# adaLN transformer block: projections, attention, top-expert routing and expert feed-forward

A Trainium2 kernel in raw Bass, and a series of changes to it. Each change is traced through the code, then its result is given.

The kernel runs as stages: `setup`, `project`, `attend`, `route` and `experts`, each with one program per engine inside an `nc.Block()`. `project` walks 16 tiles of 256 tokens and stores split q, k and v to DRAM scratch; `attend` walks 32 chunks of 128 tokens, with the output projection one chunk behind the scores and the second normalisation and router logits two chunks behind. Pool, Vector, ScalarE and TensorE pass work through counted semaphores such as `x_ready`, `var_ready` and `h_ready`, and `OwnOrder` makes an engine wait for its own earlier instructions. PSUM results pass through shared banks such as `rows_ps`, while `h` is a ring of `RING` = 3 slots that SP stores to DRAM. `experts` sorts rows by scatter, runs the shared and routed feed-forward tiles, and scatters the sums to the output.

## The inputs

The reference program's inputs, by name, type and shape:

~~~text
L0_attn_x: float32 [2, 2048, 256]
L0_attn_Wq: float32 [256, 256]
L0_attn_Wk: float32 [256, 256]
L0_attn_Wv: float32 [256, 256]
L0_attn_Wo: float32 [256, 256]
L0_ffn_w1s: float32 [256, 1024]
L0_ffn_w2s: float32 [256, 1024]
L0_ffn_w3s: float32 [1024, 256]
L0_ffn_W1: float32 [8, 256, 1024]
L0_ffn_W2: float32 [8, 256, 1024]
L0_ffn_W3: float32 [8, 1024, 256]
L0_ffn_Wg: float32 [256, 8]
L0_c: float32 [2, 256]
L0_wmod: float32 [256, 1536]
~~~

## The kernel

This version passes the check below. Parts that the changes do not touch are left out, as marked.

~~~python
import concourse.bass as bass
from concourse import mybir
from contextlib import ExitStack
F32 = mybir.dt.float32
F32R = mybir.dt.float32r
BF16 = mybir.dt.bfloat16
F16 = mybir.dt.float16
I32 = mybir.dt.int32
U32 = mybir.dt.uint32
ALU = mybir.AluOpType
ACT = mybir.ActivationFunctionType
AX = mybir.AxisListType
ds = bass.ds
P = 128
B, S, D = 2, 2048, 256
T = B * S
KD = D // P
H, HD = 16, 16
F = 1024
KF = F // P
E = 8
CHUNKS = T // P
TILE = 256
SUB = TILE // P
STEPS = T // TILE
TILES_MAX = T // TILE + E
SORTED = (TILES_MAX + 1) * TILE
XROW = D + 2
EPS = 1e-5
MASKED = -1e30
RING = 3
LOADS = 9
VROW = 50
VCOLS = 3 * HD + 1
PAIRS = H // 2
RSQRT_MAGIC = float(0x5F3759DF)
class OwnOrder:
    def __init__(self, eng, sem, passed=0):
        self.eng, self.sem, self.passed, self.n = eng, sem, passed, 0
    def __call__(self, ins):
        ins.then_inc(self.sem, 1)
        self.n += 1
    def wait(self):
        self.eng.wait_ge(self.sem, self.passed + self.n)
    def step(self, ins):
        self(ins)
        self.wait()
class Tensors:
    def __init__(self, nc, stack):
        self.nc, self.stack = nc, stack
    def sb(self, name, shape, dtype=F32):
        return self.stack.enter_context(self.nc.sbuf_tensor(name, shape, dtype))
    def ps(self, name, shape):
        return self.stack.enter_context(self.nc.psum_tensor(name, shape, F32))
    def sem(self, name):
        return self.stack.enter_context(self.nc.semaphore(name))
def rsqrt(nc, order, y, variance, v, t, g):
    n = y.shape[-1]
    order.step(nc.gpsimd.tensor_tensor(v, variance, g.eps[:, 0:n], ALU.add))
    order(nc.gpsimd.tensor_tensor(y, v, g.minus_half[:, 0:n], ALU.pow))
    order.step(nc.gpsimd.tensor_tensor(v, v, g.minus_half[:, 0:n], ALU.mult))
    for i in range(1):
        order.step(nc.gpsimd.tensor_tensor(t, y, y, ALU.mult))
        order.step(nc.gpsimd.tensor_tensor(t, t, v, ALU.mult))
        order.step(nc.gpsimd.tensor_tensor(t, t, g.three_halves[:, 0:n], ALU.add))
        last = nc.gpsimd.tensor_tensor(y, y, t, ALU.mult)
    return last
def apart(nc, g, cell=0):
    nc.vector.tensor_copy(g.scrap[:, cell:cell + 1], g.scrap[:, 1:2])
def setup(nc, g, dram):
    with ExitStack() as stack:
        t = Tensors(nc, stack)
        cond = t.sb("cond", [P, KD, B])
        cond_e = t.sb("cond_e", [P, KD, B])
        cond_silu = t.sb("cond_silu", [P, KD, B])
        cond_wide, wmod = g.cond_wide, g.wmod
        wqkv = t.sb("wqkv", [P, KD, 3 * D])
        zeros = g.zeros
        number = t.sb("number", [P, CHUNKS], I32)
# ... lines 80 to 85 left out
        with nc.Block() as block:
            @block.sync
            def _(sp):
# ... lines 89 to 100 left out
                sp.dma_start(dram["qk"].rearrange("a f t -> (a f) t")[:, 0:P].rearrange("(m p) t -> p m t", p=P),
                             zeros[:, 0:1, 0:P].broadcast_to([P, 8, P])).then_inc(pad_out, 16)
                sp.dma_start(dram["v"][0:P, :].rearrange("p (a b) -> p a b", a=2),
                             zeros[:, 0:2, 0:H * VROW // 4].rearrange("p a b -> p a b").bitcast(BF16)
# ... lines 105 to 151 left out
            def _(dve):
# ... lines 153 to 157 left out
                nc.vector.tensor_copy(
                    cond_wide[:], cond_silu[:].unsqueeze(3).broadcast_to([P, KD, B, P])).then_inc(silu_done, 1)
                dve.wait_ge(col_done, 1)
                cols = col_ps[:, 0:2 * KD * B].rearrange("p (s m b) -> p s m b", s=2, m=KD)
# ... lines 162 to 183 left out
def project(nc, g, dram):
    with ExitStack() as stack:
# ... lines 186 to 214 left out
        with nc.Block() as block:
# ... lines 216 to 220 left out
                def body(n, u, k, last):
                    if inside(last, 4):
                        sp.wait_ge(x_in[u], 16 * (k + 2))
                        load_tokens(sp, g, dram, n + 4, u)
                    sp.wait_ge(s["qk_split"], n + 3)
                    sp.dma_start(dram["qk"].rearrange("a (m p) t -> p (a m) t", p=P)[:, :, ds(n * TILE + P, TILE)],
                                 qk[:, u].rearrange("p a m t -> p (a m) t").bitcast(F32)).then_inc(qk_out[u], 16)
                    sp.wait_ge(s["v_split"], n + 3)
                    sp.dma_start(dram["v"][ds(n * TILE + P, TILE), :].rearrange("(s p) c -> p s c", p=P),
                                 v_rows[:, u].rearrange("p s h c -> p s (h c)")).then_inc(v_out[u], 16)
                    if last == STEPS - 2:
                        sp.wait_ge(g.pad_out, 32)
                        sp.wait_ge(qk_out[0], 16 * 2)
                        sp.wait_ge(v_out[0], 16 * 2)
                        load_chunk(sp, g, dram, 0, 0)
# ... lines 236 to 238 left out
            def _(pool):
# ... lines 240 to 247 left out
                def find_rstd(m, u, passed):
                    order = OwnOrder(pool, s["pool_own"], passed)
                    pool.wait_ge(s["var_ready"], m + 1)
                    rsqrt(nc, order, rstd[:, u], mean_var[:, u, :, 1], newv[:, u], newt[:, u],
                          g).then_inc(s["rstd_ready"], 1)
                    return order.n
                per = 0
                for m in range(3):
                    per = find_rstd(m, m % 2, m * per)
                def body(n, u, k, last):
                    if inside(last, 3):
                        find_rstd(n + 3, 1 - u, (n + 3) * per)
                    pool.wait_ge(s["v_1"], n + 1)
                    for c in range(SUB):
                        last_ins = nc.gpsimd.tensor_tensor(
                            v_rows[:, u, c, :, 2 * HD:3 * HD], v_rest[:, c].rearrange("p (h d) -> p h d", h=H),
                            v_rows[:, u, c, :, HD:2 * HD], ALU.subtract)
                    last_ins.then_inc(s["v_split"], 1)
                steps(pool, body)
            @block.scalar
            def _(act):
                def evacuate_h(m, u, batch):
                    act.wait_ge(s["h_transposed"], m + 1)
                    for kd in range(KD):
                        sc = g.scale_a[:].rearrange("p b m -> p (b m)")[:, ds(batch * KD + kd, 1)]
# ... lines 273 to 284 left out
                def body(n, u, k, last):
                    if inside(last, 1):
                        evacuate_h(n + 1, 1 - u, (n + 1) // (STEPS // B))
                    act.wait_ge(s["qk_done"], n + 1)
                    act.wait_ge(qk_out[u], 16 * (k + 1))
                    for half in range(2):
                        last_ins = nc.scalar.activation(
                            qk[:, u, 0, 2 * half:2 * half + 2].rearrange("p m t -> p (m t)"),
                            qk_ps[:, u, half], ACT.Copy)
                    last_ins.then_inc(s["qk_hi"], 1)
                    act.wait_ge(s["v_done"], n + 1)
                    act.wait_ge(v_out[u], 16 * (k + 1))
                    nc.scalar.activation(v_rows[:, u, :, :, 0:HD], v_ps[:, u].rearrange("p c (h d) -> p c h d", h=H),
                                         ACT.Copy).then_inc(s["v_0"], 1)
                steps(act, body)
            @block.vector
            def _(dve):
                def take_stats(m, u, k, passed):
                    order = OwnOrder(dve, s["dve_own"], passed)
                    dve.wait_ge(x_in[u], 16 * (k + 1))
                    apart(nc, g)
                    for c in range(SUB):
                        order(nc.vector.bn_stats(stats[:, u, c], g.x[:, ds(m * SUB + c, 1), 0:D].rearrange("p a d -> p (a d)")))
                    order.wait()
                    apart(nc, g, cell=2)
                    for c in range(SUB):
                        last_ins = nc.vector.bn_aggr(mean_var[:, u, c], stats[:, u, c])
                    last_ins.then_inc(s["var_ready"], 1)
                    return order.n
                def normalise(m, u):
                    dve.wait_ge(s["rstd_ready"], m + 1)
                    for c in range(SUB):
                        last_ins = nc.vector.tensor_scalar(
                            xn[:, u, c], g.x[:, ds(m * SUB + c, 1), 0:D].rearrange("p a d -> p (a d)"),
                            mean_var[:, u, c, 0:1], rstd[:, u, c:c + 1], ALU.subtract, ALU.mult)
                    last_ins.then_inc(s["xn_ready"], 1)
                def rest_of_h(m, u):
                    dve.wait_ge(s["hi_ready"], m + 1)
                    nc.vector.tensor_tensor(h_lo[:, u], h_t[:, u], h_hi[:, u].bitcast(F32),
                                            ALU.subtract).then_inc(s["lo_ready"], 1)
                per = take_stats(0, 0, 0, 0)
                take_stats(1, 1, 0, per)
# ... lines 327 to 330 left out
                def body(n, u, k, last):
                    if inside(last, 1):
                        rest_of_h(n + 1, 1 - u)
                    if inside(last, 2):
                        dve.wait_ge(s["h_transposed"], n + 1)
                        normalise(n + 2, u)
                    if inside(last, 3):
                        take_stats(n + 3, 1 - u, k + 1 + u, (n + 3) * per)
                    dve.wait_ge(s["qk_hi"], n + 1)
                    for half in range(2):
                        last_ins = nc.vector.tensor_tensor(
                            qk[:, u, 1, 2 * half:2 * half + 2].rearrange("p m t -> p (m t)"), qk_ps[:, u, half],
                            qk[:, u, 0, 2 * half:2 * half + 2].rearrange("p m t -> p (m t)").bitcast(F32), ALU.subtract)
                    last_ins.then_inc(s["qk_split"], 1)
                    dve.wait_ge(s["v_0"], n + 1)
                    dve.wait_ge(s["v_split"], n + 2)
                    nc.vector.tensor_tensor(
                        v_rest[:].rearrange("p c (h d) -> p c h d", h=H),
                        v_ps[:, u].rearrange("p c (h d) -> p c h d", h=H), v_rows[:, u, :, :, 0:HD],
                        ALU.subtract).then_inc(s["v_rest_ready"], 1)
                    dve.wait_ge(s["v_rest_ready"], n + 3)
                    nc.vector.tensor_copy(v_rows[:, u, :, :, HD:2 * HD],
                                          v_rest[:].rearrange("p c (h d) -> p c h d", h=H)).then_inc(s["v_1"], 1)
                steps(dve, body)
            @block.tensor
            def _(pe):
                def transpose_h(m, u):
                    pe.wait_ge(s["xn_ready"], m + 1)
                    for kd in range(KD):
                        for c in range(SUB):
                            last_ins = nc.tensor.transpose(h_ps[:, kd, c * P:(c + 1) * P],
                                                           xn[:, u, c, kd * P:(kd + 1) * P], g.ident[:])
                    last_ins.then_inc(s["h_transposed"], 1)
                pe.wait_ge(g.wmod_rest_in, 16)
                for b in range(B):
# ... lines 366 to 374 left out
                def body(n, u, k, last):
                    pe.wait_ge(s["lo_ready"], n + 1)
                    if inside(last, 1):
                        transpose_h(n + 1, 1 - u)
                    pe.wait_ge(s["qk_split"], n + 1)
                    for m in range(4):
                        products(nc, qk_ps[:, u, m // 2, (m % 2) * TILE:(m % 2 + 1) * TILE],
                                 [(g.wqkv_hi[:, kd, m * P:(m + 1) * P], g.wqkv_lo[:, kd, m * P:(m + 1) * P],
                                   h_hi[:, u, kd], h_lo[:, u, kd]) for kd in range(KD)], s["qk_done"] if m == 3 else None)
                    pe.wait_ge(s["v_rest_ready"], n + 1)
                    for c in range(SUB):
                        cols = slice(c * P, (c + 1) * P)
                        last_ins = products(nc, v_ps[:, u, c],
                                            [(h_hi[:, u, kd, cols], h_lo[:, u, kd, cols],
                                              g.wqkv_hi[:, kd, 2 * D:3 * D], g.wqkv_lo[:, kd, 2 * D:3 * D])
                                             for kd in range(KD)], None)
                    last_ins.then_inc(s["v_done"], 1)
# ... lines 392 to 410 left out
def attend(nc, g, dram):
    with ExitStack() as stack:
# ... lines 413 to 421 left out
        att = t.sb("att", [P, 2, PAIRS, HD])
        att_t = t.sb("att_t", [P, KD, P])
        gated = t.sb("gated", [P, D])
        stats = t.sb("stats2", [P, 6])
        mean_var = t.sb("mean_var2", [P, 2])
        newv = t.sb("newv2", [P, 1])
        rstd = t.sb("rstd2", [P, 1])
        newt = t.sb("newt2", [P, 1])
        xn = t.sb("xn2", [P, D])
        h_mul = t.sb("h_mul", [P, D])
        h = t.sb("h2", [P, RING, D])
        h_t = t.sb("h2_t", [P, KD, P])
        s_ps = t.ps("s_ps", [P, RING, 512])
        pt_ps = t.ps("pt_ps", [P, 2, 512])
        o_ps = t.ps("o_ps", [P, 2, 512])
        rows_ps = t.ps("rows_ps", [P, 512])
        h_out = [t.sem(f"h_out{r}") for r in range(RING)]
        zero_out, gates_own = t.sem("zero_out"), t.sem("gates_own")
        names = ("scored", "max_ready", "exp_done", "p_transposed", "hi_done", "lo_done", "pv_done", "o_used",
                 "att_ready", "att_transposed", "att_t_ready", "projected", "gated_ready", "x_ready", "var_ready",
                 "rstd_ready", "xn_ready", "h_ready", "h_transposed", "h_t_ready", "logits_done",
                 "logits_used", "stats_ready", "pool_own")
        s = {n: t.sem("a_" + n) for n in names}
        def chunks(body, eng):
            for c in range(2):
                body(c, c % RING, c // RING)
            with eng.Fori(0, (CHUNKS - 5) // RING) as k:
                for v in range(RING):
                    body(2 + v + RING * k, (2 + v) % RING, k + (2 + v) // RING)
            for c in range(CHUNKS - 3, CHUNKS + 2):
                body(c, c % RING, c // RING)
        def within(c, back=0, ahead=0):
            return not isinstance(c, int) or back <= c < CHUNKS + back - ahead
        def flat(a):
            return a.rearrange("p a d -> p (a d)")
        with nc.Block() as block:
            @block.sync
            def _(sp):
# ... lines 460 to 465 left out
                def pad(name, width, c):
                    rows = dram[name].rearrange("(a s p) d -> p a s d", p=P, s=SUB)
                    sp.dma_start(rows[:, :, c], g.zeros[:, c:c + 1, 0:width].broadcast_to(
                        [P, SORTED // TILE, width])).then_inc(zero_out, 16)
                def body(c, r, turn):
                    if within(c, back=2):
                        sp.wait_ge(s["h_ready"], c - 1)
                        sp.dma_start(dram["h_rows"][ds((c - 2) * P, P), :], h[:, (r + 1) % RING, :]
                                     ).then_inc(h_out[(r + 1) % RING], 16)
                    if within(c, ahead=RING):
                        sp.wait_ge(s["pv_done"], PAIRS * (c + 1) + 2)
                        load_chunk(sp, g, dram, c + RING, r)
                    if isinstance(c, int) and c < 2:
                        pad("h_sorted", D, c)
                    if isinstance(c, int) and CHUNKS - 3 <= c < CHUNKS - 1:
                        pad("x_sorted", XROW, c - (CHUNKS - 3))
                    if isinstance(c, int) and c == CHUNKS - 1:
                        load_weights(sp, g, dram["w1s"], dram["w2s"], dram["w3s"], g.shared_in)
                chunks(body, sp)
                for r in range(RING):
                    sp.wait_ge(h_out[r], 16 * ((CHUNKS - 1 - r) // RING + 2))
                sp.wait_ge(zero_out, 16 * 2 * SUB)
            @block.gpsimd
            def _(pool):
                for name, n in (("p_transposed", 2), ("pv_done", 2), ("o_used", 2), ("att_transposed", 1),
                                ("logits_used", 2)):
                    pool.sem_inc(s[name], n)
                for r in range(RING):
                    pool.sem_inc(h_out[r], 16)
                ROOT = 6
                OWN = ROOT + 1
                def body(c, r, turn):
                    if within(c, back=2):
                        order = OwnOrder(pool, s["pool_own"], OWN * (c - 2) + ROOT)
                        slot, its_turn = (r + 1) % RING, turn - (r < 2)
                        batch = (c - 2) // (CHUNKS // B)
                        pool.wait_ge(s["xn_ready"], c - 1)
                        order.step(nc.gpsimd.tensor_tensor(h_mul[:], xn[:], flat(g.scale_b[:, ds(batch, 1), :]),
                                                           ALU.mult))
                        pool.wait_ge(h_out[slot], 16 * (its_turn + 1))
                        nc.gpsimd.tensor_tensor(h[:, slot], h_mul[:], flat(g.shift_b[:, ds(batch, 1), :]),
                                                ALU.add).then_inc(s["h_ready"], 1)
                    if within(c, back=1):
                        x = flat(g.x[:, ds(c - 1, 1), 0:D])
                        pool.wait_ge(s["gated_ready"], c)
                        nc.gpsimd.tensor_tensor(x, x, gated[:], ALU.add).then_inc(s["x_ready"], 1)
                        order = OwnOrder(pool, s["pool_own"], OWN * (c - 1))
                        pool.wait_ge(s["var_ready"], c)
                        rsqrt(nc, order, rstd[:], mean_var[:, 1:2], newv[:], newt[:], g).then_inc(s["rstd_ready"], 1)
                chunks(body, pool)
            @block.scalar
            def _(act):
                def exps(n, p, r):
                    act.wait_ge(s["max_ready"], n + 1)
                    act.wait_ge(s["p_transposed"], n + 1)
                    for i in range(2):
                        ins = nc.scalar.activation(probs[:, p % 2, i], s_ps[:, r, i * 2 * P:(i + 1) * 2 * P],
                                                   ACT.Exp, bias=neg_max[:, r, i:i + 1])
                    ins.then_inc(s["exp_done"], 1)
                exps(0, 0, 0)
                def body(c, r, turn):
                    for p in range(PAIRS):
                        n = PAIRS * c + p
                        if within(c, ahead=(p == PAIRS - 1)):
                            exps(n + 1, p + 1, (PAIRS * r + p + 1) % RING)
                        if p == 3 and within(c, back=1):
                            act.wait_ge(s["att_transposed"], c + 1)
                            nc.scalar.activation(att_t[:].rearrange("p k t -> p (k t)"), rows_ps[:, 0:D],
                                                 ACT.Copy).then_inc(s["att_t_ready"], 1)
                        if p == 6 and within(c, back=2):
                            act.wait_ge(s["h_transposed"], c - 1)
                            nc.scalar.activation(h_t[:].rearrange("p k t -> p (k t)"), rows_ps[:, 0:D],
                                                 ACT.Copy).then_inc(s["h_t_ready"], 1)
                        if within(c):
                            act.wait_ge(s["p_transposed"], n + 3)
                            act.wait_ge(s["pv_done"], n + 1)
                            nc.scalar.activation(pt_hi[:, p % 2].rearrange("p a t -> p (a t)"), pt_ps[:, p % 2],
                                                 ACT.Copy).then_inc(s["hi_done"], 1)
                chunks(body, act)
            @block.vector
            def _(dve):
# ... lines 547 to 556 left out
                def divide(c, half):
# ... lines 558 to 560 left out
                    nc.vector.tensor_tensor(
                        att[:, half], att_raw[:, half], inverse[:, half].unsqueeze(2).broadcast_to([P, PAIRS, HD]),
                        ALU.mult).then_inc(s["att_ready"], 1)
                def gate(c):
                    dve.wait_ge(s["projected"], c)
                    nc.vector.tensor_tensor(gated[:], rows_ps[:, D:2 * D],
                                            flat(g.gate_a[:, ds((c - 1) // (CHUNKS // B), 1), :]),
                                            ALU.mult).then_inc(s["gated_ready"], 1)
                def statistics(c):
                    dve.wait_ge(s["x_ready"], c)
                    apart(nc, g)
                    nc.vector.bn_stats(stats[:], flat(g.x[:, ds(c - 1, 1), 0:D])).then_inc(s["stats_ready"], 1)
                def variance(c):
                    dve.wait_ge(s["stats_ready"], c)
                    apart(nc, g, cell=2)
                    nc.vector.bn_aggr(mean_var[:], stats[:]).then_inc(s["var_ready"], 1)
                def normalise(c):
                    dve.wait_ge(s["rstd_ready"], c - 1)
                    nc.vector.tensor_scalar(xn[:], flat(g.x[:, ds(c - 2, 1), 0:D]), mean_var[:, 0:1], rstd[:, 0:1],
                                            ALU.subtract, ALU.mult).then_inc(s["xn_ready"], 1)
                def keep_logits(c):
                    dve.wait_ge(s["logits_done"], c - 1)
                    nc.vector.tensor_copy(flat(g.logits[:, ds(c - 2, 1), :]), rows_ps[:, D:D + E]
                                          ).then_inc(s["logits_used"], 1)
                order = OwnOrder(dve, gates_own)
                for gate_rows in (g.gate_a, g.gate_b):
                    order.step(nc.vector.tensor_scalar(sign[:], gate_rows[:], 0.0, 2.0, ALU.is_ge, ALU.mult))
                    order.step(nc.vector.tensor_scalar(sign[:], sign[:], 1.0, None, ALU.subtract))
                    order.step(nc.vector.tensor_tensor(size[:], gate_rows[:], sign[:], ALU.mult))
# ... lines 590 to 594 left out
                def body(c, r, turn):
                    for p in range(PAIRS):
                        n = PAIRS * c + p
                        if within(c, ahead=(p >= PAIRS - 2)):
                            row_max(n + 2, (PAIRS * r + p + 2) % RING)
                        if within(c):
                            dve.wait_ge(s["hi_done"], n + 1)
                            nc.vector.tensor_tensor(pt_lo[:, p % 2].rearrange("p a t -> p (a t)"), pt_ps[:, p % 2],
                                                    pt_hi[:, p % 2].rearrange("p a t -> p (a t)"),
                                                    ALU.subtract).then_inc(s["lo_done"], 1)
                        if p == 0 and within(c, back=1):
                            sum_parts(c - 1, 1)
                        if p == 1 and within(c, back=1):
                            divide(c - 1, 1)
                        if p == 2 and within(c, back=2):
                            normalise(c)
                        if p == 4 and within(c, back=1):
                            gate(c)
                        if p == 5 and within(c, back=1):
                            statistics(c)
                        if p == 6 and within(c):
                            sum_parts(c, 0)
                        if p == 6 and within(c, back=1):
                            variance(c)
                        if p == 7 and within(c):
                            divide(c, 0)
                        if p == 7 and within(c, back=2):
                            keep_logits(c)
                chunks(body, dve)
            @block.tensor
            def _(pe):
                def which_mask(c):
                    per = CHUNKS // B
                    which = (c + per - 1) // per - c // per
                    return which if isinstance(which, int) else pe.snap(pe.to_reg(which), min_val=0, max_val=1)
                def scores(n, p, r, turn, mask, guard=True):
                    bank = (PAIRS * r + p) % RING
                    if p == 0:
                        pe.wait_ge(qkv_in[r], 16 * LOADS * (turn + 1))
                    if guard:
                        pe.wait_ge(s["exp_done"], n - 2)
# ... lines 636 to 677 left out
                def body(c, r, turn):
                    mask = which_mask(c) if within(c) else None
                    for p in range(PAIRS):
                        n = PAIRS * c + p
                        q = p + RING
                        if p == 4 and within(c, back=1):
                            pe.wait_ge(s["att_t_ready"], c)
                            multiply_rows(att_t, g.wo, D, "projected")
                        if p == 7 and within(c, back=2):
                            pe.wait_ge(s["h_t_ready"], c - 1)
                            multiply_rows(h_t, g.wg, E, "logits_done")
                        if q < PAIRS:
                            if within(c):
                                scores(n + RING, q, r, turn, mask)
                        elif within(c, ahead=1):
                            if q == PAIRS:
                                mask = which_mask(c + 1)
                            scores(n + RING, q - PAIRS, (r + 1) % RING, turn + (r + 1) // RING, mask)
                        if within(c, ahead=(p == PAIRS - 1)):
                            transpose_probs(n + 1, p + 1)
                        if p == 2 and within(c, back=1):
                            pe.wait_ge(s["att_ready"], 2 * c)
                            pe.wait_ge(s["logits_used"], c)
                            transpose_rows(att[:].rearrange("p a h d -> p (a h d)"), "att_transposed")
                        if p == 5 and within(c, back=2):
                            pe.wait_ge(s["h_ready"], c - 1)
                            if within(c, back=1):
                                pe.wait_ge(s["gated_ready"], c)
                            transpose_rows(h[:, (r + 1) % RING], "h_transposed")
                        if within(c):
                            weigh(c, n, p, r)
                chunks(body, pe)
def route(nc, g, dram):
    with ExitStack() as stack:
        t = Tensors(nc, stack)
        less_eight = t.sb("less_eight", [P, E])
        top = t.sb("top", [P, CHUNKS])
# ... lines 715 to 726 left out
        with nc.Block() as block:
            @block.sync
            def _(sp):
                load_rows(sp, g, dram, "h_rows", 0)
            @block.scalar
            def _(act):
                for i in range(3):
                    act.wait_ge(g.shared_in, 48)
                    cols = slice(i * KD * F, (i + 1) * KD * F)
                    nc.scalar.activation(g.w_hi[:, 0, cols], g.raw[:, cols], ACT.Copy).then_inc(hi_done, 1)
            @block.gpsimd
            def _(pool):
# ... lines 739 to 746 left out
                for i in range(1, 3):
                    pool.wait_ge(hi_done, i + 1)
                    cols = slice(i * KD * F, (i + 1) * KD * F)
                    nc.gpsimd.tensor_tensor(g.w_lo[:, 0, cols], g.raw[:, cols], g.w_hi[:, 0, cols].bitcast(F32),
                                            ALU.subtract).then_inc(lo_done, 1)
                pool.wait_ge(lo_done, 2)
            @block.vector
# ... lines 754 to 805 left out
            def _(pe):
# ... lines 807 to 809 left out
                nc.tensor.matmul(rank_ps[:, 0:CHUNKS * E], g.before[:], flat, start=True, stop=True)
                nc.tensor.matmul(count_ps[:, 0:CHUNKS * E], g.ones[:], flat, start=True, stop=True).then_inc(ranked, 1)
def load_rows(sp, g, dram, source, at):
    sp.dma_start(g.rows[:], dram[source][ds(at, TILE), :].rearrange("(s p) d -> p s d", p=P)
                 ).then_inc(g.rows_in, 16)
# ... lines 815 to 819 left out
PIECES = 8
PIECE = 3 * KD * F // PIECES
def experts(nc, g, dram):
    with ExitStack() as stack:
# ... lines 824 to 844 left out
        def tiles(eng, body, before=None):
# ... lines 846 to 848 left out
            body(STEPS - 1, 0, None, False, True)
            def expert(e, slot, more):
                first = eng.value_load(g.bounds[0:1, ds(e, 1)], min_val=STEPS, max_val=STEPS + TILES_MAX - 1)
                end = eng.value_load(g.bounds[0:1, ds(e + 1, 1)], min_val=STEPS + 1, max_val=STEPS + TILES_MAX)
# ... lines 853 to 866 left out
        with nc.Block() as block:
            @block.sync
            def _(sp):
                def body(i, slot, nxt, routed, last):
                    snap = (lambda v: v) if isinstance(i, int) else (lambda v: sp.snap(sp.to_reg(v)))
                    scattered = snap(SUB * 16 * (i + 1))
                    at = snap((i + 1 - STEPS if routed or last else i + 1) * TILE)
                    x_at = snap((i - STEPS) * TILE)
                    sp.wait_ge(s["h_transposed"], i + 1)
                    if not routed:
                        sp.wait_ge(s["scattered"], scattered)
                    load_rows(sp, g, dram, "h_sorted" if routed or last else "h_rows", at)
                    if routed:
                        sp.wait_ge(s["x_rows_free"], i)
                        sp.dma_start(x_rows[:], dram["x_sorted"][ds(x_at, TILE), :].rearrange(
                            "(s p) d -> p s d", p=P)).then_inc(s["x_in"], 16)
                tiles(sp, body)
                end = sp.value_load(g.bounds[0:1, E:E + 1], min_val=STEPS + E, max_val=STEPS + TILES_MAX)
                rows_all = sp.snap(sp.to_reg(16 * (end + 1)))
                sp.wait_ge(s["x_rows_free"], end)
                sp.wait_ge(s["rows_in"], rows_all)
                sp.sem_inc(s["all_stored"], 1)
            @block.gpsimd
            def _(pool):
                pool.sem_inc(s["mul_done"], 4)
                pool.sem_inc(s["y_used"], 1)
                pool.sem_inc(s["x_in"], 16 * STEPS)
                pool.sem_inc(s["gates_ready"], STEPS)
                load_next_weights(pool, 0)
                def apart_on_pool(cell):
                    return nc.gpsimd.tensor_tensor(g.scrap[:, cell:cell + 1], g.scrap[:, 1:2], g.scrap[:, 1:2], ALU.add)
                def scatter(name, index, rows, done):
                    for c in range(SUB):
                        nc.gpsimd.indirect_dma_start(
                            out=dram[name][:, :],
                            out_offset=bass.IndirectOffsetOnAxis(ap=index[:, c:c + 1], axis=0),
                            in_=rows[:, c, :], in_offset=None).then_inc(s[done], 16)
                def scatter_h(i):
                    if not (isinstance(i, int) and i == 0):
                        pool.wait_ge(s["scattered"], SUB * 16 * i)
                    pool.wait_ge(s["rows_in"], 16 * (i + 1))
                    apart_on_pool(2)
                    nc.gpsimd.tensor_copy(index_h[:], g.slots[:, ds(i * SUB, SUB)]).then_inc(s["index_h_ready"], 1)
                    pool.wait_ge(s["index_h_ready"], i + 1)
                    apart_on_pool(3)
                    scatter("h_sorted", index_h, rows, "scattered")
                def body(i, slot, nxt, routed, last):
                    if not routed and not last:
                        scatter_h(i + 1)
                    if nxt is not None:
                        for p in range(PIECES):
                            pool.wait_ge(s["hi_split"], PIECES * nxt + p + 1)
                            cols = slice(p * PIECE, (p + 1) * PIECE)
                            ins = nc.gpsimd.tensor_tensor(g.w_lo[:, 1 - slot, cols], g.raw[:, cols],
                                                          g.w_hi[:, 1 - slot, cols].bitcast(F32), ALU.subtract)
                        ins.then_inc(s["lo_split"], 1)
                    if not (isinstance(i, int) and i == 0):
                        pool.wait_ge(s["x_rows_free"], i)
                    pool.wait_ge(s["x_ready"], i + 1)
                    apart_on_pool(5)
                    where = x_rows[:, :, D] if routed else g.slots[:, ds(i * SUB, SUB)]
                    nc.gpsimd.tensor_copy(index_x[:], where).then_inc(s["index_x_ready"], 1)
                    pool.wait_ge(s["index_x_ready"], i + 1)
                    apart_on_pool(6)
                    if routed:
                        scatter("out", index_x, x_rows[:, :, 0:D], "x_rows_out")
                    else:
                        scatter("x_sorted", index_x, x_rows, "x_rows_out")
                    pool.wait_ge(s["x_rows_out"], SUB * 16 * (i + 1))
                    apart_on_pool(7).then_inc(s["x_rows_free"], 1)
                    if nxt is not None and (not isinstance(nxt, int) or nxt + 1 < E):
                        pool.wait_ge(s["lo_split"], nxt + 1)
                        apart_on_pool(4)
                        load_next_weights(pool, nxt + 1)
                scatter_h(0)
                tiles(pool, body)
            @block.scalar
            def _(act):
                def evacuate_h(i):
                    act.wait_ge(s["h_transposed"], i + 1)
                    nc.scalar.activation(h_hi[:], h_ps[:], ACT.Copy).then_inc(s["h_hi_ready"], 1)
                def body(i, slot, nxt, routed, last):
                    for j in range(KF):
                        act.wait_ge(s["gu_done"], KF * i + j + 1)
                        act.wait_ge(s["mul_done"], KF * i + j - 1 + 4)
                        nc.scalar.activation(gelu[:, j % 2], gu_ps[:, j % 4, 0:TILE], ACT.Gelu).then_inc(s["gelu_done"], 1)
                        if nxt is not None:
                            if j == 0:
                                act.wait_ge(s["raw_in"], 48 * (nxt + 1))
                            cols = slice(j * PIECE, (j + 1) * PIECE)
                            nc.scalar.activation(g.w_hi[:, 1 - slot, cols], g.raw[:, cols],
                                                 ACT.Copy).then_inc(s["hi_split"], 1)
                    evacuate_h(i + 1)
                evacuate_h(0)
                tiles(act, body)
            @block.vector
            def _(dve):
                def rest_of_h(i):
                    dve.wait_ge(s["h_hi_ready"], i + 1)
                    nc.vector.tensor_tensor(h_lo[:], h_ps[:], h_hi[:].bitcast(F32), ALU.subtract).then_inc(s["h_ready"], 1)
                def body(i, slot, nxt, routed, last):
                    def low(j):
                        dve.wait_ge(s["a_hi_done"], KF * i + j + 1)
                        nc.vector.tensor_tensor(a_lo[:, j], a[:, j % 3], a_hi[:, j].bitcast(F32),
                                                ALU.subtract).then_inc(s["a_ready"], 1)
                    for j in range(KF):
                        dve.wait_ge(s["gelu_done"], KF * i + j + 1)
                        nc.vector.tensor_tensor(a[:, j % 3], gelu[:, j % 2], gu_ps[:, j % 4, TILE:2 * TILE],
                                                ALU.mult).then_inc(s["mul_done"], 1)
                        if j:
                            low(j - 1)
# ... lines 978 to 998 left out
                    if not routed and not (isinstance(i, int) and i == 0):
                        dve.wait_ge(s["x_rows_free"], i)
                    x, n = (x_rows[:], D) if routed else (g.x[:, ds(i * SUB, SUB), :], XROW)
                    nc.vector.tensor_tensor(x_rows[:, :, 0:n], x[:, :, 0:n], gated[:, :, 0:n],
                                            ALU.add).then_inc(s["x_ready"], 1)
                nc.vector.memset(gated[:], 0.0).then_inc(s["gated_zero"], 1)
                dve.wait_ge(s["gated_zero"], 1)
# ... lines 1006 to 1008 left out
            def _(pe):
                def transpose_h(i):
                    pe.wait_ge(s["rows_in"], 16 * (i + 1))
                    for kd in range(KD):
                        for c in range(SUB):
                            ins = nc.tensor.transpose(h_ps[:, kd, c * P:(c + 1) * P], rows[:, c, kd * P:(kd + 1) * P],
                                                      g.ident[:])
                    ins.then_inc(s["h_transposed"], 1)
                def weights(slot, which, k, cols, n):
                    at = which * KD * F + k * n
                    cols = slice(at + cols.start, at + cols.stop)
                    return g.w_hi[:, slot, cols], g.w_lo[:, slot, cols]
                def body(i, slot, nxt, routed, last):
                    for j in range(KF):
                        if j == 0:
                            pe.wait_ge(s["h_ready"], i + 1)
                        pe.wait_ge(s["mul_done"], KF * i + j + 1)
                        cols = slice(j * P, (j + 1) * P)
                        for which in range(2):
                            products(nc, gu_ps[:, j % 4, which * TILE:(which + 1) * TILE],
                                     [(*weights(slot, which, kd, cols, F), h_hi[:, kd], h_lo[:, kd])
                                      for kd in range(KD)], s["gu_done"] if which else None)
                    transpose_h(i + 1)
                    pe.wait_ge(s["y_used"], i + 1)
                    for k in range(KF):
                        pe.wait_ge(s["a_ready"], KF * i + k + 1)
                        w_hi, w_lo = weights(slot, 2, k, slice(0, D), D)
                        for c in range(SUB):
                            cols = slice(c * P, (c + 1) * P)
                            out = y_ps[:, c, 0:D]
                            nc.tensor.matmul(out, a_lo[:, k, cols], w_hi, start=(k == 0), stop=False)
                            nc.tensor.matmul(out, a_hi[:, k, cols], w_lo, start=False, stop=False)
                            ins = nc.tensor.matmul(out, a_hi[:, k, cols], w_hi, start=False, stop=(k == KF - 1))
                    ins.then_inc(s["y_done"], 1)
                transpose_h(0)
                tiles(pe, body, lambda e: pe.wait_ge(s["lo_split"], e + 1))
class Globals:
    def __init__(self, t):
        self.x = t.sb("x_res", [P, CHUNKS, XROW])
        self.ident = t.sb("ident", [P, P])
        self.magic = t.sb("magic", [P, SUB])
        self.eps = t.sb("eps", [P, SUB])
        self.minus_half = t.sb("minus_half", [P, SUB])
        self.three_halves = t.sb("three_halves", [P, SUB])
        self.logits = t.sb("logits", [P, CHUNKS, E])
        self.scrap = t.sb("scrap", [P, 8])
        self.gate_b = t.sb("gate_b", [P, B, D])
        self.raw = t.sb("w_raw", [P, 3 * KD * F])
        self.shared_in = t.sem("shared_in")
        self.gate_step = t.sb("gate_step", [P, D])
# ... lines 1059 to 1092 left out
def adaln_block(nc, dram, stages=9):
    for name, shape, dtype in (("qk", [2, 2 * D, T + P], F32), ("v", [T + P, H * VROW], BF16),
                               ("h_rows", [T, D], F32), ("h_sorted", [SORTED, D], F32),
                               ("x_sorted", [SORTED, XROW], F32)):
        dram[name] = nc.dram_tensor(name + "_scratch", shape, dtype, kind="Internal").ap()
# ... lines 1098 to 1109 left out
_INPUTS = {"x": "L0_attn_x", "wq": "L0_attn_Wq", "wk": "L0_attn_Wk", "wv": "L0_attn_Wv", "wo": "L0_attn_Wo",
           "w1s": "L0_ffn_w1s", "w2s": "L0_ffn_w2s", "w3s": "L0_ffn_w3s", "W1": "L0_ffn_W1", "W2": "L0_ffn_W2",
           "W3": "L0_ffn_W3", "wg": "L0_ffn_Wg", "c": "L0_c", "wmod": "L0_wmod"}
def kernel(**inputs):
# ... lines 1114 to 1119 left out
    for short, name in _INPUTS.items():
# ... lines 1121 to 1126 left out
        dram[short] = nc.dram_tensor("in_" + short, a.shape, mybir.dt.from_np(a.dtype), kind="ExternalInput").ap()
    dram["out"] = nc.dram_tensor("out_0_dram", (T + TILE, D), mybir.dt.float32, kind="ExternalOutput").ap()
# ... lines 1129 to 1132 left out
~~~

## The check

Each version is built for the chip and then run in the instruction-level simulator with its race detector on. The run must end, and the outputs must be finite and agree with the reference within bounds. A version can fail by a data race (a PSUM bank conflict among them), a semaphore race, a deadlock, NaN or inf, wrong values, a read of memory that it has not written, or a refusal by the build. The simulator fills memory that was never written with NaN and refuses most reads of bytes that still belong to an earlier tile.

## Change 1, to the kernel above

~~~diff
--- before.py
+++ after.py
@@ -492,7 +492,7 @@
                     pool.sem_inc(s[name], n)
                 for r in range(RING):
                     pool.sem_inc(h_out[r], 16)
-                ROOT = 6
+                ROOT = 15
                 OWN = ROOT + 1
                 def body(c, r, turn):
                     if within(c, back=2):
~~~

The change sets `ROOT` in the Pool program of `attend` to 15 where it was 6, so `OWN` becomes 16 where it was 7. Two things are to be checked: whether `rsqrt` raises `pool_own` exactly `ROOT` times per chunk, and whether each `OwnOrder` wait, starting from `OWN * (c - 2) + ROOT` or `OWN * (c - 1)`, matches the increments issued by then.

`rsqrt` raises `pool_own` through `order` for the add, the `ALU.pow`, the first multiply and three steps of its single loop pass: 6 times. Its last multiply is returned uncounted and raises `rstd_ready`. The `h_mul` step adds one more, so a chunk raises `pool_own` by 7, while `ROOT` and `OWN` now say 15 and 16.

At c = 1 only the `back=1` part runs. Its base is `OWN * 0`, its waits go up to 6, and all pass. At c = 2 the `back=2` part takes the base 16 * 0 + 15. Its `order.step` raises the semaphore from 6 to 7 and then waits for 16. Every later increment stands behind that wait in Pool's own program.

Pool therefore never issues the add that raises `h_ready`, nor the second `x_ready`. SP waits for `h_ready` 1 before its store, PE waits for it at p = 5, ScalarE waits for `h_transposed` 1 from PE at p = 6, and Vector waits in `statistics(2)` for `x_ready` 2. No engine can release Pool, so the program deadlocks.

Verdict: it deadlocks.

Result: the version deadlocked.

~~~text
DeadlockException: Deadlock detected!
simulate(): machine quiescent with 7 timeline(s) still parked — deadlock:
  Core 0: PL waits for an instruction of its own.
  The program has branches, so an instruction said to be still to come may never run.
  Core 0: PL is stuck at I-9445 (FusedRegOps, just before kernel.py:506): a_pool_own (Sem168) is 7 and must be >= 16. PL I-1348 (TensorTensor, kernel.py:503) adds 1 on each pass of its loop, and PL is stuck in that loop at I-9445; 49 more instructions would add to it.
  Core 0: SP is stuck at I-9421 (FusedRegOps, just before kernel.py:473): a_h_ready (Sem162) is 0 and must be >= 1. PL I-1367 (TensorTensor, kernel.py:506) would add 1, but comes 2 instructions after I-9445, where PL is stuck; 7 more instructions would add to it.
[cut]
~~~

## Change 2, to the kernel above

~~~diff
--- before.py
+++ after.py
@@ -572,7 +572,7 @@
                     nc.vector.bn_stats(stats[:], flat(g.x[:, ds(c - 1, 1), 0:D])).then_inc(s["stats_ready"], 1)
                 def variance(c):
                     dve.wait_ge(s["stats_ready"], c)
-                    apart(nc, g, cell=2)
+                    apart(nc, g)
                     nc.vector.bn_aggr(mean_var[:], stats[:]).then_inc(s["var_ready"], 1)
                 def normalise(c):
                     dve.wait_ge(s["rstd_ready"], c - 1)
~~~

In `variance` of `attend`, the `apart` call now writes its default column 0 of `g.scrap` where it wrote column 2. Two things are to be checked: whether the `apart` in `variance` still separates `bn_aggr` from the Vector instructions before it as required, and whether its write to `g.scrap[:, 0:1]` is ordered after the one in `statistics` by the wait on `stats_ready`.

`variance` first waits for `stats_ready` to reach c, then issues `apart`, then `bn_aggr`. The diff moves only the copy's destination by two elements along the free dimension: the source `g.scrap[:, 1:2]`, the start partition and the place in the queue stay. The Trainium skill's VectorE page judges holding by start quadrants, which are equal here, and `stats` itself is ordered by the semaphore. The separation holds.

In `statistics(c)` the column 0 copy stands ahead of `bn_stats`, which raises `stats_ready` to c. Vector is a strict FIFO in the Trainium skill's TensorE page, so the wait in `variance(c)` covers that copy, and the second write follows the first.

The next write to column 0 is in `statistics(c + 1)`, behind `x_ready` >= c + 1. Pool raises that in its body c + 1, after body c passed `pool.wait_ge(s["var_ready"], c)`. The `bn_aggr` that raises `var_ready` to c is queued behind the copy of `variance(c)`. Each write to the column is thus ordered after the previous one, from c = 1 through 32.

Verdict: it passes the check.

Result: the version passed the check.

## Change 3, to the kernel above

~~~diff
--- before.py
+++ after.py
@@ -428,7 +428,6 @@
         rstd = t.sb("rstd2", [P, 1])
         newt = t.sb("newt2", [P, 1])
         xn = t.sb("xn2", [P, D])
-        h_mul = t.sb("h_mul", [P, D])
         h = t.sb("h2", [P, RING, D])
         h_t = t.sb("h2_t", [P, KD, P])
         s_ps = t.ps("s_ps", [P, RING, 512])
@@ -439,7 +438,7 @@
         zero_out, gates_own = t.sem("zero_out"), t.sem("gates_own")
         names = ("scored", "max_ready", "exp_done", "p_transposed", "hi_done", "lo_done", "pv_done", "o_used",
                  "att_ready", "att_transposed", "att_t_ready", "projected", "gated_ready", "x_ready", "var_ready",
-                 "rstd_ready", "xn_ready", "h_ready", "h_transposed", "h_t_ready", "logits_done",
+                 "h_ready", "h_transposed", "h_t_ready", "logits_done",
                  "logits_used", "stats_ready", "pool_own")
         s = {n: t.sem("a_" + n) for n in names}
         def chunks(body, eng):
@@ -492,26 +491,26 @@
                     pool.sem_inc(s[name], n)
                 for r in range(RING):
                     pool.sem_inc(h_out[r], 16)
-                ROOT = 6
-                OWN = ROOT + 1
+                OWN = 10
                 def body(c, r, turn):
-                    if within(c, back=2):
-                        order = OwnOrder(pool, s["pool_own"], OWN * (c - 2) + ROOT)
-                        slot, its_turn = (r + 1) % RING, turn - (r < 2)
-                        batch = (c - 2) // (CHUNKS // B)
-                        pool.wait_ge(s["xn_ready"], c - 1)
-                        order.step(nc.gpsimd.tensor_tensor(h_mul[:], xn[:], flat(g.scale_b[:, ds(batch, 1), :]),
-                                                           ALU.mult))
-                        pool.wait_ge(h_out[slot], 16 * (its_turn + 1))
-                        nc.gpsimd.tensor_tensor(h[:, slot], h_mul[:], flat(g.shift_b[:, ds(batch, 1), :]),
-                                                ALU.add).then_inc(s["h_ready"], 1)
                     if within(c, back=1):
                         x = flat(g.x[:, ds(c - 1, 1), 0:D])
+                        batch = (c - 1) // (CHUNKS // B)
+                        slot, its_turn = (r + 2) % RING, turn - (r < 1)
                         pool.wait_ge(s["gated_ready"], c)
                         nc.gpsimd.tensor_tensor(x, x, gated[:], ALU.add).then_inc(s["x_ready"], 1)
                         order = OwnOrder(pool, s["pool_own"], OWN * (c - 1))
                         pool.wait_ge(s["var_ready"], c)
-                        rsqrt(nc, order, rstd[:], mean_var[:, 1:2], newv[:], newt[:], g).then_inc(s["rstd_ready"], 1)
+                        order.step(rsqrt(nc, order, rstd[:], mean_var[:, 1:2], newv[:], newt[:], g))
+                        order.step(nc.gpsimd.tensor_tensor(xn[:], x, mean_var[:, 0:1].broadcast_to([P, D]),
+                                                           ALU.subtract))
+                        order.step(nc.gpsimd.tensor_tensor(xn[:], xn[:], rstd[:].broadcast_to([P, D]), ALU.mult))
+                        order.step(nc.gpsimd.tensor_tensor(xn[:], xn[:], flat(g.scale_b[:, ds(batch, 1), :]),
+                                                           ALU.mult))
+                        pool.wait_ge(h_out[slot], 16 * (its_turn + 1))
+                        nc.gpsimd.tensor_tensor(h[:, slot], xn[:], flat(g.shift_b[:, ds(batch, 1), :]),
+                                                ALU.add).then_inc(s["h_ready"], 1)
+                        assert order.n == OWN
                 chunks(body, pool)
             @block.scalar
             def _(act):
@@ -574,10 +573,6 @@
                     dve.wait_ge(s["stats_ready"], c)
                     apart(nc, g, cell=2)
                     nc.vector.bn_aggr(mean_var[:], stats[:]).then_inc(s["var_ready"], 1)
-                def normalise(c):
-                    dve.wait_ge(s["rstd_ready"], c - 1)
-                    nc.vector.tensor_scalar(xn[:], flat(g.x[:, ds(c - 2, 1), 0:D]), mean_var[:, 0:1], rstd[:, 0:1],
-                                            ALU.subtract, ALU.mult).then_inc(s["xn_ready"], 1)
                 def keep_logits(c):
                     dve.wait_ge(s["logits_done"], c - 1)
                     nc.vector.tensor_copy(flat(g.logits[:, ds(c - 2, 1), :]), rows_ps[:, D:D + E]
@@ -606,8 +601,6 @@
                             sum_parts(c - 1, 1)
                         if p == 1 and within(c, back=1):
                             divide(c - 1, 1)
-                        if p == 2 and within(c, back=2):
-                            normalise(c)
                         if p == 4 and within(c, back=1):
                             gate(c)
                         if p == 5 and within(c, back=1):
~~~

The change moves `attend`'s normalisation from Vector to Pool, drops `h_mul`, `rstd_ready` and `xn_ready`, and writes `h` one iteration earlier. Two things are to be checked: whether `slot`, `its_turn` and the remaining waits keep `h[:, slot]` intact until its DMA and `transpose_rows` have read it, and whether the `pool_own` and `var_ready` waits order every access to `xn`, `rstd` and `mean_var`.

Pool's body c now writes chunk c - 1 to slot `(r + 2) % RING`, which is (c - 1) % 3, and `turn - (r < 1)` is (c - 1) // 3, so the `h_out` wait covers the slot's previous store. `gated_ready` >= c follows PE's p = 4 work of body c, behind the slot's earlier transpose at body c - 2. `h` is safe. `rsqrt` counts 6 and four more steps make `OWN` = 10, each awaited; Vector rewrites `mean_var` only after the next `x_ready`. The second place holds too.

What breaks is `rows_ps`, 512 floats, one PSUM bank. At c = 33 `within(c, back=1)` is false, so PE's `transpose_rows` waits only for `h_ready` 32. Pool now raises that in body 32 after `var_ready` 32, from `variance(32)` at p = 6. `keep_logits(32)` reads the bank at p = 7, behind it. PE's last `logits_used` wait, 32 at c = 32, covers `keep_logits(31)`, given the initial 2.

Previously `h_ready` 32 followed `normalise(33)`, queued behind that read. Now PE's write and Vector's read are unordered, a collision that a chip can also suffer.

Verdict: it fails with a data race.

Result: the version failed with a data race.

~~~text
PsumBankConflict: PSUM bank conflict (core 0): PE WRITE(rows_ps) and the earlier DVE READ(rows_ps) both use PSUM bank 7, partitions 0-31, and nothing orders them: the earlier instruction is DVE instruction #1122 and engine PE is only synchronized with DVE instructions through #1121. Two engines may not access one 2048-byte PSUM bank within the same 32-partition quadrant at the same time, reads included and whether or not their bytes overlap (here partitions 0-127 on DVE and 0-127 on PE): the bank is one single-ported RAM per partition and the hardware does not arbitrate. On trn2 the NEFF runs to completion and NRT reports TRAINIUM_NC_ERROR_TYPE_PSUM_COLLISION (NRT_EXEC_COMPLETED_WITH_ERR, code 1004), a colliding read can return corrupted data and a colliding Activation or DVE write is mostly dropped; measured for every pairing of a PE write, an Activation read or write and a DVE read or write in one block, clean across quadrants and across banks. Order the two with a semaphore wait, or put them on different banks. (neuron-cc's scheduler fences such pairs, in a pass concourse does not run; Tile serializes the accesses to each PSUM bank.)
[cut]
~~~
